# A change to a kernel

A Trainium2 kernel in raw Bass. Each change is traced through the code before it is run; then its result is given, and at the end why.

## The inputs

From the reference program:

~~~python
kernel_name = 'mk_adj_preln_d2_adj_r2_13f6dd'
~~~

The reference program's inputs, by name, type and shape:

~~~text
x: float32 [2048, 512]
adj: float32 [2048, 2048]
L0_gnn_adj_scaling_factor: float32 []
L0_gnn_weight: float32 [512, 512]
L0_gnn_wgt_alpha: float32 []
L0_gnn_act_alpha: float32 []
L0_gnn_act_alpha2: float32 []
~~~

## The kernel

This version passes the check below. Parts that the changes do not touch are left out, as marked.

~~~python
import numpy as np
import concourse.bass as bass
from concourse import mybir
from contextlib import ExitStack
P = 128
N = 2048
D = 512
T = N // P
KD = D // P
W = N // 2
B = W // P
UNITS = 2 * T
PAIR = 2 * N
ACT_LEVELS = 2 ** 4 - 1
WGT_LEVELS = 2 ** 3 - 1
SA = 256.0
SG = 256.0
SZ = 32.0
GROUPS = (0, 4, 10, T)
MAGIC = 1.5 * 2.0 ** 23
EPS = 1e-5
SPILL = 7
def gnn_kernel(nc, x, adj, adj_scale, weight, wgt_alpha, act_alpha, act_alpha2, out):
    f32, f16 = mybir.dt.float32, mybir.dt.float16
    ALU, ACT = mybir.AluOpType, mybir.ActivationFunctionType
    ds = bass.ds
    ctx = ExitStack()
    with ctx:
        def sb(name, cols, dt=f32):
            return ctx.enter_context(nc.sbuf_tensor(name, [P, cols], dt))
        def pb(name, cols, dt=f32):
            return ctx.enter_context(nc.psum_tensor(name, [P, cols], dt))
        def sem(name):
            return ctx.enter_context(nc.semaphore(name))
        z_dram = nc.dram_tensor("z_spill", [T - SPILL, P, 2 * D], f16, kind="Internal").ap()
        at = sb("at", T * PAIR, f16)
        feat = sb("feat", T * D)
        featp = feat[:, :].bitcast(f16)
        small = sb("small", T * D, f16)
# ... lines 40 to 44 left out
        mean_of = sb("mean_of", P)
        scal = sb("scal", 4)
        rec = sb("rec", 4)
        cst = sb("cst", 8)
        c_act, c_sup, c_out, c_wgt = cst[:, 0:1], cst[:, 1:2], cst[:, 2:3], cst[:, 3:4]
        pos_magic, neg_magic, b_wgt = cst[:, 4:5], cst[:, 5:6], cst[:, 6:7]
        st = sb("st", 4 * 6)
        mv = sb("mv", T * 2)
        mv3 = mv[:, :].rearrange("p (t two) -> p t two", two=2)
# ... lines 54 to 56 left out
        var = sb("var", 2 * T)
        inv = sb("inv", 2 * T)
# ... lines 59 to 62 left out
        rd = sb("rd", T)
        shift = sb("shift", T)
        cz = sb("cz", T)
        wstat = sb("wstat", 4)
        neg_mean = wstat[:, 2:3]
        def late(tile, off, cols, dt):
            v = at[:, tile * PAIR + off:tile * PAIR + off + cols * (2 if dt == f32 else 1)]
            return v.bitcast(f32) if dt == f32 else v
        acc = late(15, 0, N, f32)
        w_raw = late(14, 0, KD * D, f32)
        w_int = late(13, 0, KD * D, f16)
        hq = [late(13, 2048 + 1024 * k, 2 * D, f16) for k in range(2)]
        xq = [late(12, 2048 * k, 2 * D, f32) for k in range(2)]
        sq = [late(11, 2048 * k, 2 * D, f32) for k in range(2)]
        hT = [late(10, 1024 * k, 2 * D, f16) for k in range(2)]
        ps_t = [pb(f"ps_t{k}", W, f16) for k in range(2)]
# ... lines 79 to 81 left out
        ps_m = pb("ps_m", D)
        def t_bank(q, part):
            return ps_t[part][:, :] if q % 2 == 0 else ps_uh[:, part * W:(part + 1) * W]
        def sup_banks(m):
            return ps_u if m % 2 == 0 else ps_p
        scal_in = sem("scal_in")
        w_in = sem("w_in")
        x_in = [sem(f"x_in{n}") for n in range(T // 2)]
        a_arr = [sem(f"a_arr{k}") for k in range(4)]
        x1_stored = sem("x1_stored")
# ... lines 92 to 98 left out
        var_ready = sem("var_ready")
        sd_ready = sem("sd_ready")
        wst_ready = sem("wst_ready")
        neg_mean_ready = sem("neg_mean_ready")
        wst_ps = sem("wst_ps")
        w_scaled = sem("w_scaled")
        w_clipped = sem("w_clipped")
        w_ready = sem("w_ready")
        c_wgt_ready = sem("c_wgt_ready")
        shift_ready = sem("shift_ready")
        xn_ready = sem("xn_ready")
        xq_ready = sem("xq_ready")
        hq_ready = sem("hq_ready")
        hT_ps = sem("hT_ps")
        hT_ready = sem("hT_ready")
        sup_ps = sem("sup_ps")
        sup_out = sem("sup_out")
        sup_clamped = sem("sup_clamped")
        sq_ready = sem("sq_ready")
# ... lines 118 to 126 left out
        prod_free = sem("prod_free")
# ... lines 128 to 141 left out
        def unit_in(k):
            return a_in[:, k * W:(k + 1) * W]
        def part(k, lo):
            return split[:, (2 * k + lo) * W:(2 * k + lo + 1) * W]
        def at_half(r, lo, h):
            return at[:, ds(r * PAIR + lo * N + h * W, W)]
        def at_block(r, lo, j):
            return at[:, ds(r * PAIR + lo * N + j * P, P)]
        def g_part(t, lo):
            return featp[:, ds(t * 2 * D + lo * D, D)]
        def z_part(j, lo):
            if j < SPILL:
                return small[:, (2 * j + lo) * D:(2 * j + lo + 1) * D]
            return g_part(j - SPILL, lo)
        @block.sync
        def _(sp):
            def load_x(n):
                sp.dma_start(feat3[:, 2 * n:2 * n + 2, :], x_tiles[:, 2 * n:2 * n + 2, :]).then_inc(x_in[n], 16)
            load_x(0)
            sp.dma_start(w_raw.rearrange("p (k d) -> p k d", d=D),
                         weight.rearrange("(k p) d -> p k d", p=P)).then_inc(w_in, 16)
            load_x(1)
            for n, v in enumerate((adj_scale, wgt_alpha, act_alpha, act_alpha2)):
                sp.dma_start(scal[:, n:n + 1], v.partition_broadcast(P)).then_inc(scal_in, 16)
            for n in range(2, T // 2):
                load_x(n)
            def rows(lot, k):
                sp.dma_start(unit_in(k), adj[ds((2 * lot + k // 2) * P, P), (k % 2) * W:(k % 2 + 1) * W])\
                  .then_inc(a_arr[k], 16)
# ... lines 171 to 178 left out
            def store_x1(n, t, k):
                sp.wait_ge(prod_free, 2 + t + k)
                if not (isinstance(n, int) and n == 0):
                    sp.wait_ge(x1_stored, 16 * n)
                sp.dma_start(out_tiles[:, ds(t, k), :], feat3[:, ds(t, k), :]).then_inc(x1_stored, 16)
            store_x1(0, 0, 4)
            store_x1(1, 4, 4)
            def columns(lot, k):
                sp.dma_start(unit_in(k).rearrange("p (j c) -> p j c", c=P),
                             adj_cols[:, (k % 2) * B:(k % 2 + 1) * B, ds((2 * lot + k // 2) * P, P)])\
                  .then_inc(a_arr[k], 16)
# ... lines 190 to 196 left out
            def spill(m, n):
                sp.wait_ge(prod_free, 18 + m + 1)
                sp.dma_start(z_dram[ds(m - SPILL, 1), :, :].rearrange("a p d -> p (a d)"),
                             tmpp[:, n * 2 * D:(n + 1) * 2 * D]).then_inc(z_stored[n], 16)
            def sum_lot(c, last, spills):
                for k in range(4):
                    if not last:
                        sp.wait_ge(slo, 4 * c + k + 1)
                        columns(c + 1, k)
                    if spills and k == 1:
                        spill(2 * c - 1, 1)
                if spills:
                    spill(2 * c, 0)
# ... lines 210 to 215 left out
            for k in range(T - SPILL):
                m = SPILL + k
                sp.wait_ge(half_used, UNITS - 1 if k < B else UNITS)
                sp.wait_ge(z_stored[m % 2], 16 * ((m - SPILL) // 2 + 1))
                sp.dma_start(featp[:, k * 2 * D:(k + 1) * 2 * D], z_dram[k]).then_inc(z_back[k], 16)
            def load_x1(t, n):
                sp.dma_start(a_in[:, n * D:(n + 1) * D], out[ds(t * P, P), :]).then_inc(x1_back[n], 16)
            def store_out(t, n):
                sp.wait_ge(prod_free, 34 + t + 1)
                sp.dma_start(out[ds(t * P, P), :], a_in[:, (2 + n) * D:(3 + n) * D]).then_inc(out_stored[n], 16)
            sp.wait_ge(slo, UNITS)
# ... lines 227 to 238 left out
        def _(pool):
            nc.gpsimd.memset(mean_of[:, :], 1.0 / P).then_inc(consts, 1)
            nc.gpsimd.memset(ident[:, :], 0.0).then_inc(consts, 1)
            pool.wait_ge(consts, 2)
            nc.gpsimd.affine_select(out=ident[:, :], in_=ident[:, :], compare_op=ALU.not_equal, fill=1.0,
                                    base=0, pattern=[[-1, P]], channel_multiplier=1).then_inc(consts, 1)
            def accumulate(lot, k, first):
                half = acc[:, (k % 2) * W:(k % 2 + 1) * W]
                pool.wait_ge(a_arr[k], 16 * (lot + 1))
                if first and k < 2:
                    nc.gpsimd.tensor_scalar(half, unit_in(k), 0.0, 1.0, ALU.add, ALU.mult).then_inc(acc_done, 1)
                else:
                    pool.wait_ge(acc_done, 4 * lot + k - 1)
                    nc.gpsimd.tensor_tensor(half, half, unit_in(k), ALU.add).then_inc(acc_done, 1)
            pool.wait_ge(w_clipped, 1)
            nc.gpsimd.tensor_scalar(w_raw, w_raw, MAGIC, 1.0, ALU.add, ALU.mult).then_inc(w_ready, 1)
            pool.wait_ge(w_ready, 1)
            nc.gpsimd.tensor_scalar(w_int, w_raw, -MAGIC, 1.0, ALU.add, ALU.mult).then_inc(w_ready, 1)
            for n in range(T // 2):
                pool.wait_ge(sup_clamped, n + 1)
                nc.gpsimd.tensor_scalar(small[:, 2 * n * D:2 * (n + 1) * D], sq[n % 2], -MAGIC, 1.0,
                                        ALU.add, ALU.mult).then_inc(sq_ready, 1)
                if 2 <= n < 6:
                    accumulate(0, n - 2, True)
            with pool.Fori(1, UNITS // 4) as lot:
                for k in range(4):
                    accumulate(lot, k, False)
        @block.scalar
        def _(act):
            def root(n, a, b):
                act.wait_ge(var_ready, n)
                nc.scalar.activation(nt1[:, a:b] if isinstance(a, int) else nt1[:, ds(a, b)],
                                     var[:, a:b] if isinstance(a, int) else var[:, ds(a, b)],
                                     ACT.Sqrt).then_inc(sd_ready, 1)
            act.wait_ge(w_in, 16)
            nc.scalar.activation(w_int, w_raw, ACT.Copy, accum_out=wstat[:, 0:1]).then_inc(wst_ready, 1)
            act.wait_ge(wst_ps, 1)
            nc.scalar.activation(neg_mean, ps_m[:, 0:1], ACT.Copy, scale=-1.0 / (KD * D)).then_inc(neg_mean_ready, 1)
            act.wait_ge(neg_mean_ready, 1)
            nc.scalar.activation(w_int, w_raw, ACT.Square, bias=neg_mean,
                                 accum_out=wstat[:, 1:2]).then_inc(wst_ready, 1)
            root(1, GROUPS[0], GROUPS[1])
            root(2, T, T + 1)
            def hi_rows(u, q, lot):
                act.wait_ge(a_arr[q % 4], 16 * (lot + 1))
                if not (isinstance(u, int) and u < 2):
                    act.wait_ge(thi_ps, u - 1)
                    act.wait_ge(lo_ready, u - 1)
                nc.scalar.activation(part(q % 2, 0), unit_in(q % 4), ACT.Copy, scale=SA,
                                     accum_out=rowsum[:, ds(u, 1)]).then_inc(hi_ready, 1)
            def hi_columns(u, r, q):
                act.wait_ge(thi_ps, u + 1)
                nc.scalar.activation(at_half(r, 0, q % 2), t_bank(q, 0), ACT.Copy).then_inc(athi, 1)
            def normalise(n):
                if n == 0 or 2 * n in GROUPS:
                    act.wait_ge(shift_ready, 1 + GROUPS.index(2 * n))
                if n >= 2:
                    act.wait_ge(hq_ready, n - 1)
                nc.scalar.activation(xq[n % 2][:, 0:D], feat[:, 2 * n * D:(2 * n + 1) * D], ACT.Identity,
                                     bias=shift[:, 2 * n:2 * n + 1],
                                     scale=rd[:, 2 * n:2 * n + 1]).then_inc(xn_ready, 1)
            normalise(0)
            act.wait_ge(c_wgt_ready, 1)
            nc.scalar.activation(w_raw, w_raw, ACT.Identity, bias=b_wgt, scale=c_wgt).then_inc(w_scaled, 1)
            root(3, GROUPS[1], GROUPS[2])
            normalise(1)
            for n in range(T // 2 + 2):
                if n < T // 2:
                    if n == 3:
                        root(4, GROUPS[2], GROUPS[3])
                    act.wait_ge(xq_ready, n + 1)
                    if n >= 2:
                        act.wait_ge(hT_ps, n - 1)
                    nc.scalar.activation(hq[n % 2], xq[n % 2], ACT.Relu, bias=neg_magic).then_inc(hq_ready, 1)
                    if n + 2 < T // 2:
                        normalise(n + 2)
                if 1 <= n <= T // 2:
                    m = n - 1
                    act.wait_ge(hT_ps, m + 1)
                    if m >= 2:
                        act.wait_ge(sup_ps, m - 1)
                    nc.scalar.activation(hT[m % 2], ps_t[m % 2][:, :], ACT.Copy).then_inc(hT_ready, 1)
                if n in (6, 7):
                    hi_rows(n - 6, n - 6, 0)
                if n >= 2:
                    m = n - 2
                    act.wait_ge(sup_ps, m + 1)
                    if m >= 2:
                        act.wait_ge(sq_ready, m - 1)
                    nc.scalar.activation(sq[m % 2], sup_banks(m)[:, :], ACT.Identity,
                                         bias=pos_magic, scale=c_sup).then_inc(sup_out, 1)
                if n == T // 2:
                    hi_columns(0, 0, 0)
            with act.Fori(0, (UNITS - 4) // 4) as b:
                for q in range(4):
                    u = 4 * b + q + 2
                    hi_rows(u, q + 2, b + (q + 2) // 4)
                    hi_columns(u - 1, 2 * b + (q + 1) // 2, q + 1)
            for u in (UNITS - 2, UNITS - 1):
                hi_rows(u, u % 4, u // 4)
                if u == UNITS - 1:
                    act.wait_ge(col_ps, 1)
                hi_columns(u - 1, (u - 1) // 2, u - 1)
            hi_columns(UNITS - 1, T - 1, 1)
            root(5, 0, T + 8)
            def g_hi(first, stored, tiles):
                act.wait_ge(x1_stored, stored)
                for n in range(tiles):
                    act.wait_ge(gt_ready, first + n + 1)
                    nc.scalar.activation(g_part(first + n, 0), tmp[:, (n % 2) * D:(n % 2 + 1) * D],
                                         ACT.Relu).then_inc(ghi, 1)
            def sum_hi(c, k):
                v = 4 * c + k
                act.wait_ge(sum_ready, v + 1)
                if not (isinstance(c, int) and v < 2):
                    act.wait_ge(half_used, v - 1)
                nc.scalar.activation(part(k % 2, 0), unit_in(k), ACT.Copy).then_inc(shi, 1)
            g_hi(0, 16, 4)
            root(6, T + 8, T + 10)
# ... lines 358 to 365 left out
            def z_hi(m, k, spilled):
                act.wait_ge(half_used, 2 * m + 2)
                if spilled == 2:
                    act.wait_ge(z_stored[k], 8 * (m - SPILL - 1 + k))
                dst = tmpp[:, k * 2 * D:k * 2 * D + D] if spilled else small[:, ds(m * 2 * D, D)]
                nc.scalar.activation(dst, ps_p[:, k * D:(k + 1) * D], ACT.Copy,
                                     scale=cz[:, ds(m, 1)]).then_inc(zhi, 1)
            def act_sums(c, first, spilled):
                if not first:
                    sum_hi(c, 0)
                    sum_hi(c, 1)
                    z_hi(2 * c - 1, 1, spilled)
                sum_hi(c, 2)
                sum_hi(c, 3)
                z_hi(2 * c, 0, spilled)
# ... lines 381 to 388 left out
        def _(dve):
            count = [0]
            def link(ins):
                count[0] += 1
                ins.then_inc(chain, 1)
                dve.wait_ge(chain, count[0])
            def link_at(base, ins):
                ins.then_inc(chain, 1)
                dve.wait_ge(chain, base + 1)
                return base + 1
            def newton(n, a, w, base, extra=None):
                s = (lambda t: t[:, ds(a, w)])
                dve.wait_ge(sd_ready, n)
                base = link_at(base, nc.vector.reciprocal(s(inv), s(nt1)))
                base = link_at(base, nc.vector.tensor_tensor(s(nt2), s(inv), s(inv), ALU.mult))
                base = link_at(base, nc.vector.tensor_tensor(s(nt2), s(nt2), s(var), ALU.mult))
                base = link_at(base, nc.vector.tensor_scalar(s(nt2), s(nt2), -0.5, 1.5, ALU.mult, ALU.add))
                return link_at(base, nc.vector.tensor_tensor(s(inv), s(inv), s(nt2), ALU.mult))
            link(nc.vector.memset(pos_magic, MAGIC))
            nc.vector.memset(neg_magic, -MAGIC).then_inc(prod_free, 2)
            def row_stats(n):
                dve.wait_ge(x_in[n], 16)
                for t in (2 * n, 2 * n + 1):
                    last = nc.vector.bn_stats(st[:, 6 * (t % 4):6 * (t % 4) + 6], feat[:, t * D:(t + 1) * D])
                link(last)
                for t in (2 * n, 2 * n + 1):
                    last = nc.vector.bn_aggr(mv[:, 2 * t:2 * t + 2], st[:, 6 * (t % 4):6 * (t % 4) + 6])
                link(last)
            def group_var(a, b):
                nc.vector.tensor_scalar(var[:, a:b], mv3[:, a:b, 1], EPS, None, ALU.add).then_inc(var_ready, 1)
            def group_scale(n, a, b):
                count[0] = newton(n, a, b - a, count[0])
                link(nc.vector.tensor_scalar(rd[:, a:b], inv[:, a:b], c_act, None, ALU.mult))
                nc.vector.scalar_tensor_tensor(shift[:, a:b], mv3[:, a:b, 0], -1.0, rd[:, a:b],
                                               ALU.mult, ALU.mult).then_inc(shift_ready, 1)
            def quantise(n):
                if n >= 2:
                    dve.wait_ge(hq_ready, n - 1)
                t = 2 * n + 1
                link(nc.vector.tensor_scalar(xq[n % 2][:, D:2 * D], feat[:, t * D:(t + 1) * D],
                                             mv[:, 2 * t:2 * t + 1], rd[:, t:t + 1], ALU.subtract, ALU.mult))
                dve.wait_ge(xn_ready, n + 1)
                nc.vector.tensor_scalar(xq[n % 2], xq[n % 2], float(ACT_LEVELS), MAGIC, ALU.min, ALU.add)\
                  .then_inc(xq_ready, 1)
            def clip_support(m):
                dve.wait_ge(sup_out, m + 1)
                nc.vector.tensor_scalar(sq[m % 2], sq[m % 2], MAGIC, MAGIC + ACT_LEVELS, ALU.max, ALU.min)\
                  .then_inc(sup_clamped, 1)
            row_stats(0)
            row_stats(1)
            group_var(GROUPS[0], GROUPS[1])
            dve.wait_ge(scal_in, 64)
            link(nc.vector.reciprocal(rec[:, :], scal[:, :]))
            nc.vector.tensor_scalar(c_act, rec[:, 2:3], float(ACT_LEVELS), None, ALU.mult)
            link(nc.vector.tensor_scalar(c_sup, scal[:, 2:3], scal[:, 1:2], 1.0 / WGT_LEVELS, ALU.mult, ALU.mult))
            nc.vector.tensor_scalar(c_sup, c_sup, rec[:, 3:4], None, ALU.mult)
            link(nc.vector.tensor_scalar(c_out, rec[:, 0:1], scal[:, 0:1], scal[:, 3:4], ALU.mult, ALU.mult))
            link(nc.vector.tensor_scalar(c_out, c_out, 1.0 / (ACT_LEVELS * SA), None, ALU.mult))
            row_stats(2)
            dve.wait_ge(wst_ps, 2)
            nc.vector.tensor_scalar(var[:, T:T + 1], ps_m[:, 1:2], float(P) / float(D * D - 1), None, ALU.mult)\
              .then_inc(var_ready, 1)
            group_scale(1, GROUPS[0], GROUPS[1])
            dve.wait_ge(var_ready, 2)
            count[0] = newton(2, T, 1, count[0])
            link(nc.vector.tensor_scalar(c_wgt, inv[:, T:T + 1], rec[:, 1:2], float(WGT_LEVELS), ALU.mult, ALU.mult))
            nc.vector.tensor_scalar(b_wgt, neg_mean, c_wgt, None, ALU.mult).then_inc(c_wgt_ready, 1)
            quantise(0)
            row_stats(3)
            row_stats(4)
            group_var(GROUPS[1], GROUPS[2])
            dve.wait_ge(w_scaled, 1)
            nc.vector.tensor_scalar(w_raw, w_raw, float(WGT_LEVELS), -float(WGT_LEVELS),
                                    ALU.min, ALU.max).then_inc(w_clipped, 1)
            quantise(1)
            row_stats(5)
            group_scale(3, GROUPS[1], GROUPS[2])
            quantise(2)
            row_stats(6)
            quantise(3)
            row_stats(7)
            group_var(GROUPS[2], GROUPS[3])
            clip_support(0)
            quantise(4)
            group_scale(4, GROUPS[2], GROUPS[3])
            clip_support(1)
            for n in range(5, T // 2):
                quantise(n)
                clip_support(n - 3)
            clip_support(T // 2 - 3)
            clip_support(T // 2 - 2)
            def lo_rows(u, q):
                dve.wait_ge(hi_ready, u + 1)
                if not (isinstance(u, int) and u < 2):
                    dve.wait_ge(tlo_ps, u - 1)
                nc.vector.scalar_tensor_tensor(part(q % 2, 1), unit_in(q % 4), SA, part(q % 2, 0),
                                               ALU.mult, ALU.subtract).then_inc(lo_ready, 1)
            def lo_columns(u, r, q):
                dve.wait_ge(tlo_ps, u + 1)
                nc.vector.tensor_copy(at_half(r, 1, q % 2), t_bank(q, 1)).then_inc(atlo, 1)
            def x1_tile(r, bank, base):
                dve.wait_ge(prod_done, r + 1)
                xr = feat[:, ds(r * D, D)]
                nc.vector.scalar_tensor_tensor(xr, bank, c_out, xr, ALU.mult, ALU.add).then_inc(prod_free, 1)
                dve.wait_ge(prod_free, r + 3)
                nc.vector.memset(pause[:, :], 0.0)
                base = link_at(base, nc.vector.bn_stats(st[:, 0:6], xr))
                nc.vector.memset(pause[:, :], 0.0)
                base = link_at(base, nc.vector.bn_aggr(agg[:, :], st[:, 0:6]))
                nc.vector.tensor_copy(mean[:, ds(r, 1)], agg[:, 0:1])
                return link_at(base, nc.vector.tensor_scalar(var[:, ds(T + r, 1)], agg[:, 1:2], EPS, None, ALU.add))
            PER_TILE = 3
            def dve_rows(b, base):
                for q in range(4):
                    u = 4 * b + q + 2
                    lo_rows(u, q + 2)
                    lo_columns(u - 1, 2 * b + (q + 1) // 2, q + 1)
                    if q == 1 and not isinstance(b, int):
                        x1_tile(b - 1, ps_p[:, ds(((b - 1) % 2) * D, D)], base)
            lo_rows(0, 0)
            lo_rows(1, 1)
            lo_columns(0, 0, 0)
            clip_support(T // 2 - 1)
            dve_rows(0, None)
            base = count[0]
# ... lines 514 to 531 left out
            count[0] = x1_tile(T // 2 - 1, ps_p[:, D:2 * D], count[0])
            nc.vector.memset(pause[:, :], 0.0).then_inc(var_ready, 1)
            count[0] = newton(5, 0, T + 8, count[0])
            link(nc.vector.tensor_tensor(inv[:, 0:T], inv[:, 0:T], mask[:, :], ALU.mult))
            link(nc.vector.tensor_scalar(cz[:, :], inv[:, 0:T], 0.5 * SZ / (SA * SG), None, ALU.mult))
            link(nc.vector.scalar_tensor_tensor(rd[:, 0:8], inv[:, T:T + 8], SG, inv[:, 0:8], ALU.mult, ALU.mult))
            def g_tiles(first, tiles):
                for a in range(0, tiles, 2):
                    for n in range(2):
# ... lines 541 to 543 left out
                        nc.vector.tensor_scalar(tmp[:, n * D:(n + 1) * D], feat[:, ds(t * D, D)],
                                                mean[:, ds(t, 1)], rd[:, ds(t, 1)],
                                                ALU.subtract, ALU.mult).then_inc(gt_ready, 1)
                    for n in range(2):
                        t = first + a + n
                        dve.wait_ge(ghi, t + 1)
                        nc.vector.scalar_tensor_tensor(g_part(t, 1), tmp[:, n * D:(n + 1) * D], 0.0, g_part(t, 0),
                                                       ALU.max, ALU.subtract).then_inc(g_ready, 1)
            def x1_pair(k, base):
                r = 2 * k + 8
                for n in range(2):
                    base = x1_tile(r + n, ps_p[:, n * D:(n + 1) * D], base)
                nc.vector.memset(pause[:, :], 0.0).then_inc(var_ready, 1)
                base = newton(6 + k, T + r, 2, base)
                return link_at(base, nc.vector.scalar_tensor_tensor(
                    rd[:, ds(r, 2)], inv[:, ds(T + r, 2)], SG, inv[:, ds(r, 2)], ALU.mult, ALU.mult))
            PER_PAIR = 12
            def sum_unit(c, k, diag_half, base):
# ... lines 562 to 567 left out
                if h == diag_half:
                    base = link_at(base, last)
                    diag = a_in[:, ds(k * W + (i - B * h) * P, P)]
                    last = nc.vector.scalar_tensor_tensor(diag, ident[:, :], 2 * SA, diag, ALU.mult, ALU.add)
                last.then_inc(sum_ready, 1)
                return base
            def sum_lo(c, k):
                dve.wait_ge(shi, 4 * c + k + 1)
                nc.vector.tensor_tensor(part(k % 2, 1), unit_in(k), part(k % 2, 0), ALU.subtract).then_inc(slo, 1)
            g_tiles(0, 4)
            base = x1_pair(0, count[0])
# ... lines 579 to 591 left out
            def z_lo(m, k, spilled):
                dve.wait_ge(zhi, m + 1)
                if spilled:
                    hi, lo = tmpp[:, k * 2 * D:k * 2 * D + D], tmpp[:, k * 2 * D + D:(k + 1) * 2 * D]
                else:
                    hi, lo = small[:, ds(m * 2 * D, D)], small[:, ds(m * 2 * D + D, D)]
                nc.vector.scalar_tensor_tensor(lo, ps_p[:, k * D:(k + 1) * D], cz[:, ds(m, 1)], hi,
                                               ALU.mult, ALU.subtract).then_inc(prod_free, 1)
            def dve_sums(c, first, spilled, diag_half, base):
                if not first:
# ... lines 602 to 613 left out
            PER_LOT = 6
# ... lines 615 to 621 left out
            def out_tile(c, n):
                t = 2 * c + n
                dve.wait_ge(y_done, t + 1)
                dve.wait_ge(x1_back[n], 16 * (c + 1))
                if not (isinstance(c, int) and c == 0):
                    dve.wait_ge(out_stored[n], 16 * c)
                nc.vector.scalar_tensor_tensor(a_in[:, (2 + n) * D:(3 + n) * D], ps_p[:, n * D:(n + 1) * D],
                                               1.0 / (SA * SZ), a_in[:, n * D:(n + 1) * D],
                                               ALU.mult, ALU.add).then_inc(prod_free, 1)
            for n in range(2):
                out_tile(0, n)
# ... lines 633 to 635 left out
        @block.tensor
        def _(pe):
            pe.wait_ge(consts, 3)
            for n in range(2):
                pe.wait_ge(wst_ready, n + 1)
                nc.tensor.matmul(ps_m[:, n:n + 1], mean_of[:, :], wstat[:, n:n + 1], start=True, stop=True)\
                  .then_inc(wst_ps, 1)
            def support(m):
                pe.wait_ge(hT_ready, m + 1)
                if m >= 2:
                    pe.wait_ge(sup_out, m - 1)
                ps = sup_banks(m)
                for t in range(2):
                    for k in range(KD):
                        last = nc.tensor.matmul(ps[:, t * D:(t + 1) * D],
                                                hT[m % 2][:, (t * KD + k) * P:(t * KD + k + 1) * P],
                                                w_int[:, k * D:(k + 1) * D], start=(k == 0), stop=(k == KD - 1))
                last.then_inc(sup_ps, 1)
            for n in range(T // 2):
                pe.wait_ge(hq_ready, n + 1)
                if n >= 2:
                    pe.wait_ge(hT_ready, n - 1)
                for k in range(2 * KD):
                    last = nc.tensor.transpose(ps_t[n % 2][:, k * P:(k + 1) * P], hq[n % 2][:, k * P:(k + 1) * P],
                                               ident[:, :])
                last.then_inc(hT_ps, 1)
                if n == 0:
                    pe.wait_ge(w_ready, 2)
                else:
                    support(n - 1)
            def turn(u, q):
                for lo, ready, freed, done in ((0, hi_ready, athi, thi_ps), (1, lo_ready, atlo, tlo_ps)):
                    pe.wait_ge(ready, u + 1)
                    if not (isinstance(u, int) and u < 2):
                        pe.wait_ge(freed, u - 1)
                    for k in range(B):
                        last = nc.tensor.transpose(t_bank(q, lo)[:, k * P:(k + 1) * P],
                                                   part(q % 2, lo)[:, k * P:(k + 1) * P], ident[:, :])
                    last.then_inc(done, 1)
            pe.wait_ge(hT_ready, T // 2)
            turn(0, 0)
            support(T // 2 - 1)
            pe.wait_ge(sup_out, T // 2 - 1)
            turn(1, 1)
            pe.wait_ge(sup_out, T // 2)
            pe.wait_ge(sq_ready, T // 2)
            def layer0(r, bank, js):
                if js[0] == 0:
                    pe.wait_ge(prod_free, r + 1)
                    pe.wait_ge(athi, 2 * r + 2)
                    pe.wait_ge(atlo, 2 * r + 2)
                for j in js:
                    for lo in range(2):
                        last = nc.tensor.matmul(bank, at_block(r, lo, j),
                                                small[:, j * D:(j + 1) * D],
                                                start=(j == 0 and lo == 0), stop=(j == T - 1 and lo == 1))
                if js[-1] == T - 1:
                    last.then_inc(prod_done, 1)
            with pe.Fori(0, (UNITS - 4) // 4) as b:
                for q in range(4):
# ... lines 696 to 699 left out
            turn(UNITS - 1, 1)
            pe.wait_ge(acc_done, UNITS)
            for j in range(T):
                last = nc.tensor.matmul(ps_m[:, 8 + j:9 + j], acc[:, j * P:(j + 1) * P], mean_of[:, 0:1],
                                        start=True, stop=True)
            last.then_inc(col_ps, 1)
            layer0(T // 2 - 1, ps_p[:, D:2 * D], list(range(8, T)))
            with pe.Fori(T // 4, T // 2) as c:
                for k in range(2):
                    layer0(2 * c + k, ps_p[:, k * D:(k + 1) * D], list(range(T)))
            def second(c, k, first):
                v, i, n = 4 * c + k, 2 * c + k // 2, k // 2
                if k % 2 == 0:
                    pe.wait_ge(prod_free, T + 1 + i)
                pe.wait_ge(slo, v + 1)
                for b in range(B):
                    j = (k % 2) * B + b
                    if first:
                        pe.wait_ge(g_ready, j + 1)
                    for lo, g_lo in ((0, 0), (0, 1), (1, 0)):
                        last = nc.tensor.matmul(ps_p[:, n * D:(n + 1) * D], part(k % 2, lo)[:, b * P:(b + 1) * P],
                                                g_part(j, g_lo), start=(j == 0 and lo + g_lo == 0),
                                                stop=(j == T - 1 and lo == 1))
                last.then_inc(half_used, 1)
            for k in range(4):
                second(0, k, k < 2)
# ... lines 726 to 728 left out
            def third(c, n, first):
                i = 2 * c + n
                pe.wait_ge(prod_free, 2 * T + 1 + i)
                for j in range(T):
                    if first and j >= SPILL:
                        pe.wait_ge(z_back[j - SPILL], 16)
                    for lo, z_lo in ((0, 0), (0, 1), (1, 0)):
                        last = nc.tensor.matmul(ps_p[:, n * D:(n + 1) * D], at_block(i, lo, j), z_part(j, z_lo),
                                                start=(j == 0 and lo + z_lo == 0), stop=(j == T - 1 and lo == 1))
                last.then_inc(y_done, 1)
# ... lines 739 to 743 left out
_INS = ["x", "adj", "L0_gnn_adj_scaling_factor", "L0_gnn_weight", "L0_gnn_wgt_alpha", "L0_gnn_act_alpha",
        "L0_gnn_act_alpha2"]
def kernel(**inputs):
# ... lines 747 to 750 left out
    for name in _INS:
# ... lines 752 to 755 left out
        args.append(nc.dram_tensor(f"in_{name}", a.shape, mybir.dt.from_np(a.dtype), kind="ExternalInput").ap())
    args.append(nc.dram_tensor("out_0", (N, D), mybir.dt.float32, kind="ExternalOutput").ap())
# ... lines 758 to 761 left out
~~~

## The check

Each version is built for the chip and then run in the instruction-level simulator with its race detector on. The run must end, and the outputs must be finite and agree with the reference within bounds. A version can fail by a data race, a semaphore race, a deadlock, NaN or inf, wrong values, a read of memory that it has not written, or a refusal by the build. The simulator fills memory that was never written with NaN and refuses most reads of bytes that still belong to an earlier tile.

## Change 1, to the kernel above

~~~diff
--- before.py
+++ after.py
@@ -16,9 +16,10 @@
 SA = 256.0
 SG = 256.0
 SZ = 32.0
-GROUPS = (0, 4, 10, T)
+GROUPS = (0, 2, 6, 10, T)
 MAGIC = 1.5 * 2.0 ** 23
 EPS = 1e-5
+ACT_COPIES = 4
 SPILL = 7
 def gnn_kernel(nc, x, adj, adj_scale, weight, wgt_alpha, act_alpha, act_alpha2, out):
     f32, f16 = mybir.dt.float32, mybir.dt.float16
@@ -47,7 +48,7 @@
         rec = sb("rec", 4)
         cst = sb("cst", 8)
         c_act, c_sup, c_out, c_wgt = cst[:, 0:1], cst[:, 1:2], cst[:, 2:3], cst[:, 3:4]
-        pos_magic, neg_magic, b_wgt = cst[:, 4:5], cst[:, 5:6], cst[:, 6:7]
+        pos_magic, b_wgt = cst[:, 4:5], cst[:, 5:6]
         st = sb("st", 4 * 6)
         mv = sb("mv", T * 2)
         mv3 = mv[:, :].rearrange("p (t two) -> p t two", two=2)
@@ -64,7 +65,6 @@
         shift = sb("shift", T)
         cz = sb("cz", T)
         wstat = sb("wstat", 4)
-        neg_mean = wstat[:, 2:3]
         def late(tile, off, cols, dt):
             v = at[:, tile * PAIR + off:tile * PAIR + off + cols * (2 if dt == f32 else 1)]
             return v.bitcast(f32) if dt == f32 else v
@@ -85,7 +85,7 @@
         def sup_banks(m):
             return ps_u if m % 2 == 0 else ps_p
         scal_in = sem("scal_in")
-        w_in = sem("w_in")
+        w_in = [sem("w_in0"), sem("w_in1")]
         x_in = [sem(f"x_in{n}") for n in range(T // 2)]
         a_arr = [sem(f"a_arr{k}") for k in range(4)]
         x1_stored = sem("x1_stored")
@@ -99,10 +99,8 @@
         var_ready = sem("var_ready")
         sd_ready = sem("sd_ready")
         wst_ready = sem("wst_ready")
-        neg_mean_ready = sem("neg_mean_ready")
         wst_ps = sem("wst_ps")
         w_scaled = sem("w_scaled")
-        w_clipped = sem("w_clipped")
         w_ready = sem("w_ready")
         c_wgt_ready = sem("c_wgt_ready")
         shift_ready = sem("shift_ready")
@@ -157,9 +155,10 @@
         def _(sp):
             def load_x(n):
                 sp.dma_start(feat3[:, 2 * n:2 * n + 2, :], x_tiles[:, 2 * n:2 * n + 2, :]).then_inc(x_in[n], 16)
+            for h in range(2):
+                sp.dma_start(w_raw[:, 2 * h * D:2 * (h + 1) * D].rearrange("p (k d) -> p k d", d=D),
+                             weight.rearrange("(k p) d -> p k d", p=P)[:, 2 * h:2 * h + 2, :]).then_inc(w_in[h], 16)
             load_x(0)
-            sp.dma_start(w_raw.rearrange("p (k d) -> p k d", d=D),
-                         weight.rearrange("(k p) d -> p k d", p=P)).then_inc(w_in, 16)
             load_x(1)
             for n, v in enumerate((adj_scale, wgt_alpha, act_alpha, act_alpha2)):
                 sp.dma_start(scal[:, n:n + 1], v.partition_broadcast(P)).then_inc(scal_in, 16)
@@ -250,16 +249,25 @@
                 else:
                     pool.wait_ge(acc_done, 4 * lot + k - 1)
                     nc.gpsimd.tensor_tensor(half, half, unit_in(k), ALU.add).then_inc(acc_done, 1)
-            pool.wait_ge(w_clipped, 1)
-            nc.gpsimd.tensor_scalar(w_raw, w_raw, MAGIC, 1.0, ALU.add, ALU.mult).then_inc(w_ready, 1)
-            pool.wait_ge(w_ready, 1)
-            nc.gpsimd.tensor_scalar(w_int, w_raw, -MAGIC, 1.0, ALU.add, ALU.mult).then_inc(w_ready, 1)
+            def rows_out(n):
+                pool.wait_ge(xq_ready, n + 1)
+                if n >= 2:
+                    pool.wait_ge(hT_ps, n - 1)
+                nc.gpsimd.tensor_scalar(hq[n % 2], xq[n % 2], -MAGIC, 1.0, ALU.add, ALU.mult).then_inc(hq_ready, 1)
+            def support_out(m):
+                pool.wait_ge(sup_clamped, m + 1)
+                nc.gpsimd.tensor_scalar(small[:, 2 * m * D:2 * (m + 1) * D], sq[m % 2], -MAGIC, 1.0,
+                                        ALU.add, ALU.mult).then_inc(sq_ready, 1)
             for n in range(T // 2):
-                pool.wait_ge(sup_clamped, n + 1)
-                nc.gpsimd.tensor_scalar(small[:, 2 * n * D:2 * (n + 1) * D], sq[n % 2], -MAGIC, 1.0,
-                                        ALU.add, ALU.mult).then_inc(sq_ready, 1)
-                if 2 <= n < 6:
-                    accumulate(0, n - 2, True)
+                rows_out(n)
+                if n >= 3:
+                    support_out(n - 3)
+            for k in range(2):
+                accumulate(0, k, True)
+            for m in range(T // 2 - 3, T // 2):
+                support_out(m)
+            for k in (2, 3):
+                accumulate(0, k, True)
             with pool.Fori(1, UNITS // 4) as lot:
                 for k in range(4):
                     accumulate(lot, k, False)
@@ -270,15 +278,6 @@
                 nc.scalar.activation(nt1[:, a:b] if isinstance(a, int) else nt1[:, ds(a, b)],
                                      var[:, a:b] if isinstance(a, int) else var[:, ds(a, b)],
                                      ACT.Sqrt).then_inc(sd_ready, 1)
-            act.wait_ge(w_in, 16)
-            nc.scalar.activation(w_int, w_raw, ACT.Copy, accum_out=wstat[:, 0:1]).then_inc(wst_ready, 1)
-            act.wait_ge(wst_ps, 1)
-            nc.scalar.activation(neg_mean, ps_m[:, 0:1], ACT.Copy, scale=-1.0 / (KD * D)).then_inc(neg_mean_ready, 1)
-            act.wait_ge(neg_mean_ready, 1)
-            nc.scalar.activation(w_int, w_raw, ACT.Square, bias=neg_mean,
-                                 accum_out=wstat[:, 1:2]).then_inc(wst_ready, 1)
-            root(1, GROUPS[0], GROUPS[1])
-            root(2, T, T + 1)
             def hi_rows(u, q, lot):
                 act.wait_ge(a_arr[q % 4], 16 * (lot + 1))
                 if not (isinstance(u, int) and u < 2):
@@ -290,45 +289,44 @@
                 act.wait_ge(thi_ps, u + 1)
                 nc.scalar.activation(at_half(r, 0, q % 2), t_bank(q, 0), ACT.Copy).then_inc(athi, 1)
             def normalise(n):
-                if n == 0 or 2 * n in GROUPS:
-                    act.wait_ge(shift_ready, 1 + GROUPS.index(2 * n))
+                if 2 * n in GROUPS:
+                    g = GROUPS.index(2 * n)
+                    root(g + 1, GROUPS[g] + (g > 0), GROUPS[g + 1] + 1)
+                    act.wait_ge(shift_ready, g + 1)
                 if n >= 2:
                     act.wait_ge(hq_ready, n - 1)
-                nc.scalar.activation(xq[n % 2][:, 0:D], feat[:, 2 * n * D:(2 * n + 1) * D], ACT.Identity,
-                                     bias=shift[:, 2 * n:2 * n + 1],
-                                     scale=rd[:, 2 * n:2 * n + 1]).then_inc(xn_ready, 1)
+                for t in (2 * n, 2 * n + 1):
+                    last = nc.scalar.activation(xq[n % 2][:, (t % 2) * D:(t % 2 + 1) * D], feat[:, t * D:(t + 1) * D],
+                                                ACT.Relu, bias=shift[:, t:t + 1], scale=rd[:, t:t + 1])
+                last.then_inc(xn_ready, 1)
+            def copy_transposes(m):
+                act.wait_ge(hT_ps, m + 1)
+                if m >= 2:
+                    act.wait_ge(sup_ps, m - 1)
+                nc.scalar.activation(hT[m % 2], ps_t[m % 2][:, :], ACT.Copy).then_inc(hT_ready, 1)
+            def scale_support(m):
+                act.wait_ge(sup_ps, m + 1)
+                if m >= 2:
+                    act.wait_ge(sq_ready, m - 1)
+                nc.scalar.activation(sq[m % 2], sup_banks(m)[:, :], ACT.Identity,
+                                     bias=pos_magic, scale=c_sup).then_inc(sup_out, 1)
             normalise(0)
             act.wait_ge(c_wgt_ready, 1)
-            nc.scalar.activation(w_raw, w_raw, ACT.Identity, bias=b_wgt, scale=c_wgt).then_inc(w_scaled, 1)
-            root(3, GROUPS[1], GROUPS[2])
-            normalise(1)
-            for n in range(T // 2 + 2):
-                if n < T // 2:
-                    if n == 3:
-                        root(4, GROUPS[2], GROUPS[3])
-                    act.wait_ge(xq_ready, n + 1)
-                    if n >= 2:
-                        act.wait_ge(hT_ps, n - 1)
-                    nc.scalar.activation(hq[n % 2], xq[n % 2], ACT.Relu, bias=neg_magic).then_inc(hq_ready, 1)
-                    if n + 2 < T // 2:
-                        normalise(n + 2)
-                if 1 <= n <= T // 2:
-                    m = n - 1
-                    act.wait_ge(hT_ps, m + 1)
-                    if m >= 2:
-                        act.wait_ge(sup_ps, m - 1)
-                    nc.scalar.activation(hT[m % 2], ps_t[m % 2][:, :], ACT.Copy).then_inc(hT_ready, 1)
-                if n in (6, 7):
-                    hi_rows(n - 6, n - 6, 0)
-                if n >= 2:
-                    m = n - 2
-                    act.wait_ge(sup_ps, m + 1)
-                    if m >= 2:
-                        act.wait_ge(sq_ready, m - 1)
-                    nc.scalar.activation(sq[m % 2], sup_banks(m)[:, :], ACT.Identity,
-                                         bias=pos_magic, scale=c_sup).then_inc(sup_out, 1)
-                if n == T // 2:
-                    hi_columns(0, 0, 0)
+            for h in range(2):
+                half = w_raw[:, 2 * h * D:2 * (h + 1) * D]
+                nc.scalar.activation(half, half, ACT.Identity, bias=b_wgt, scale=c_wgt).then_inc(w_scaled, 1)
+            for n in range(1, T // 2):
+                normalise(n)
+                if 2 <= n < ACT_COPIES + 2:
+                    copy_transposes(n - 2)
+                if n >= 3:
+                    scale_support(n - 3)
+            hi_rows(0, 0, 0)
+            scale_support(T // 2 - 3)
+            hi_rows(1, 1, 0)
+            scale_support(T // 2 - 2)
+            hi_columns(0, 0, 0)
+            scale_support(T // 2 - 1)
             with act.Fori(0, (UNITS - 4) // 4) as b:
                 for q in range(4):
                     u = 4 * b + q + 2
@@ -404,8 +402,7 @@
                 base = link_at(base, nc.vector.tensor_tensor(s(nt2), s(nt2), s(var), ALU.mult))
                 base = link_at(base, nc.vector.tensor_scalar(s(nt2), s(nt2), -0.5, 1.5, ALU.mult, ALU.add))
                 return link_at(base, nc.vector.tensor_tensor(s(inv), s(inv), s(nt2), ALU.mult))
-            link(nc.vector.memset(pos_magic, MAGIC))
-            nc.vector.memset(neg_magic, -MAGIC).then_inc(prod_free, 2)
+            nc.vector.memset(pos_magic, MAGIC).then_inc(prod_free, 2)
             def row_stats(n):
                 dve.wait_ge(x_in[n], 16)
                 for t in (2 * n, 2 * n + 1):
@@ -415,27 +412,45 @@
                     last = nc.vector.bn_aggr(mv[:, 2 * t:2 * t + 2], st[:, 6 * (t % 4):6 * (t % 4) + 6])
                 link(last)
             def group_var(a, b):
-                nc.vector.tensor_scalar(var[:, a:b], mv3[:, a:b, 1], EPS, None, ALU.add).then_inc(var_ready, 1)
+                nc.vector.tensor_scalar(var[:, a + 1:b + 1], mv3[:, a:b, 1], EPS, None, ALU.add).then_inc(var_ready, 1)
             def group_scale(n, a, b):
-                count[0] = newton(n, a, b - a, count[0])
-                link(nc.vector.tensor_scalar(rd[:, a:b], inv[:, a:b], c_act, None, ALU.mult))
+                skip = 1 if a else 0
+                count[0] = newton(n, a + skip, b - a + 1 - skip, count[0])
+                link(nc.vector.tensor_scalar(rd[:, a:b], inv[:, a + 1:b + 1], c_act, None, ALU.mult))
                 nc.vector.scalar_tensor_tensor(shift[:, a:b], mv3[:, a:b, 0], -1.0, rd[:, a:b],
                                                ALU.mult, ALU.mult).then_inc(shift_ready, 1)
             def quantise(n):
-                if n >= 2:
-                    dve.wait_ge(hq_ready, n - 1)
-                t = 2 * n + 1
-                link(nc.vector.tensor_scalar(xq[n % 2][:, D:2 * D], feat[:, t * D:(t + 1) * D],
-                                             mv[:, 2 * t:2 * t + 1], rd[:, t:t + 1], ALU.subtract, ALU.mult))
                 dve.wait_ge(xn_ready, n + 1)
                 nc.vector.tensor_scalar(xq[n % 2], xq[n % 2], float(ACT_LEVELS), MAGIC, ALU.min, ALU.add)\
                   .then_inc(xq_ready, 1)
+            def copy_transposes(m):
+                dve.wait_ge(hT_ps, m + 1)
+                dve.wait_ge(sup_ps, m - 1)
+                nc.vector.tensor_copy(hT[m % 2], ps_t[m % 2][:, :]).then_inc(hT_ready, 1)
             def clip_support(m):
                 dve.wait_ge(sup_out, m + 1)
                 nc.vector.tensor_scalar(sq[m % 2], sq[m % 2], MAGIC, MAGIC + ACT_LEVELS, ALU.max, ALU.min)\
                   .then_inc(sup_clamped, 1)
+            def quantise_weights(h):
+                half = w_raw[:, 2 * h * D:2 * (h + 1) * D]
+                dve.wait_ge(w_scaled, h + 1)
+                link(nc.vector.tensor_scalar(half, half, MAGIC, MAGIC + WGT_LEVELS, ALU.add, ALU.min))
+                nc.vector.tensor_scalar(w_int[:, 2 * h * D:2 * (h + 1) * D], half, MAGIC - WGT_LEVELS, -MAGIC,
+                                        ALU.max, ALU.add).then_inc(w_ready, 1)
+            for k in range(KD):
+                if k % 2 == 0:
+                    dve.wait_ge(w_in[k // 2], 16)
+                last = nc.vector.bn_stats(st[:, 6 * k:6 * k + 6], w_raw[:, k * D:(k + 1) * D])
+            link(last)
+            nc.vector.bn_aggr(wstat[:, 0:2], st[:, 0:6 * KD]).then_inc(wst_ready, 1)
+            dve.wait_ge(wst_ready, 1)
+            dve.wait_ge(wst_ps, 1)
+            link(nc.vector.tensor_tensor(wstat[:, 2:3], wstat[:, 0:1], ps_m[:, 0:1], ALU.subtract))
+            nc.vector.scalar_tensor_tensor(wstat[:, 3:4], wstat[:, 2:3], wstat[:, 2:3], wstat[:, 1:2],
+                                           ALU.mult, ALU.add).then_inc(wst_ready, 1)
             row_stats(0)
-            row_stats(1)
+            dve.wait_ge(wst_ps, 2)
+            nc.vector.tensor_scalar(var[:, 0:1], ps_m[:, 1:2], float(D * D) / float(D * D - 1), None, ALU.mult)
             group_var(GROUPS[0], GROUPS[1])
             dve.wait_ge(scal_in, 64)
             link(nc.vector.reciprocal(rec[:, :], scal[:, :]))
@@ -444,39 +459,36 @@
             nc.vector.tensor_scalar(c_sup, c_sup, rec[:, 3:4], None, ALU.mult)
             link(nc.vector.tensor_scalar(c_out, rec[:, 0:1], scal[:, 0:1], scal[:, 3:4], ALU.mult, ALU.mult))
             link(nc.vector.tensor_scalar(c_out, c_out, 1.0 / (ACT_LEVELS * SA), None, ALU.mult))
+            group_scale(1, GROUPS[0], GROUPS[1])
+            link(nc.vector.tensor_scalar(c_wgt, inv[:, 0:1], rec[:, 1:2], float(WGT_LEVELS), ALU.mult, ALU.mult))
+            nc.vector.tensor_scalar(b_wgt, ps_m[:, 0:1], c_wgt, -1.0, ALU.mult, ALU.mult).then_inc(c_wgt_ready, 1)
+            row_stats(1)
+            quantise(0)
             row_stats(2)
-            dve.wait_ge(wst_ps, 2)
-            nc.vector.tensor_scalar(var[:, T:T + 1], ps_m[:, 1:2], float(P) / float(D * D - 1), None, ALU.mult)\
-              .then_inc(var_ready, 1)
-            group_scale(1, GROUPS[0], GROUPS[1])
-            dve.wait_ge(var_ready, 2)
-            count[0] = newton(2, T, 1, count[0])
-            link(nc.vector.tensor_scalar(c_wgt, inv[:, T:T + 1], rec[:, 1:2], float(WGT_LEVELS), ALU.mult, ALU.mult))
-            nc.vector.tensor_scalar(b_wgt, neg_mean, c_wgt, None, ALU.mult).then_inc(c_wgt_ready, 1)
-            quantise(0)
+            group_var(GROUPS[1], GROUPS[2])
+            quantise_weights(0)
+            group_scale(2, GROUPS[1], GROUPS[2])
+            quantise_weights(1)
             row_stats(3)
+            quantise(1)
             row_stats(4)
-            group_var(GROUPS[1], GROUPS[2])
-            dve.wait_ge(w_scaled, 1)
-            nc.vector.tensor_scalar(w_raw, w_raw, float(WGT_LEVELS), -float(WGT_LEVELS),
-                                    ALU.min, ALU.max).then_inc(w_clipped, 1)
-            quantise(1)
+            group_var(GROUPS[2], GROUPS[3])
+            quantise(2)
+            group_scale(3, GROUPS[2], GROUPS[3])
             row_stats(5)
-            group_scale(3, GROUPS[1], GROUPS[2])
-            quantise(2)
+            quantise(3)
             row_stats(6)
-            quantise(3)
-            row_stats(7)
-            group_var(GROUPS[2], GROUPS[3])
             clip_support(0)
             quantise(4)
-            group_scale(4, GROUPS[2], GROUPS[3])
+            row_stats(7)
+            group_var(GROUPS[3], GROUPS[4])
             clip_support(1)
-            for n in range(5, T // 2):
+            group_scale(4, GROUPS[3], GROUPS[4])
+            for n in range(ACT_COPIES + 1, T // 2):
                 quantise(n)
+                copy_transposes(n - 1)
                 clip_support(n - 3)
-            clip_support(T // 2 - 3)
-            clip_support(T // 2 - 2)
+            copy_transposes(T // 2 - 1)
             def lo_rows(u, q):
                 dve.wait_ge(hi_ready, u + 1)
                 if not (isinstance(u, int) and u < 2):
@@ -506,7 +518,9 @@
                     if q == 1 and not isinstance(b, int):
                         x1_tile(b - 1, ps_p[:, ds(((b - 1) % 2) * D, D)], base)
             lo_rows(0, 0)
+            clip_support(T // 2 - 3)
             lo_rows(1, 1)
+            clip_support(T // 2 - 2)
             lo_columns(0, 0, 0)
             clip_support(T // 2 - 1)
             dve_rows(0, None)
@@ -636,9 +650,9 @@
         @block.tensor
         def _(pe):
             pe.wait_ge(consts, 3)
-            for n in range(2):
+            for n, col in enumerate((0, 3)):
                 pe.wait_ge(wst_ready, n + 1)
-                nc.tensor.matmul(ps_m[:, n:n + 1], mean_of[:, :], wstat[:, n:n + 1], start=True, stop=True)\
+                nc.tensor.matmul(ps_m[:, n:n + 1], mean_of[:, :], wstat[:, col:col + 1], start=True, stop=True)\
                   .then_inc(wst_ps, 1)
             def support(m):
                 pe.wait_ge(hT_ready, m + 1)
~~~

### Trace

1. The diff, in order.
- `GROUPS = (0, 2, 6, 10, T)` gives four row groups instead of three; `ACT_COPIES = 4` is new.
- `neg_magic` and `neg_mean` go; `b_wgt` moves to `cst[:, 5:6]`. `w_in` becomes two semaphores; `neg_mean_ready` and `w_clipped` go.
- Sync: the weight arrives in two halves, ahead of x.
- Pool: it now writes `hq` (`hq_ready`); weight rounding leaves it; `support_out` and `accumulate` are reordered.
- Scalar: weight statistics go; `normalise` does both tiles with Relu and issues `root`; `copy_transposes` runs for m=0..3 only; the tail is reordered.
- Vector: weight statistics through `bn_stats`, var/inv indices shifted by one, `quantise_weights`, `copy_transposes` for m=4..7, clips moved.
- Tensor: the second statistics matmul reads `wstat[:, 3:4]`.

2. Weight load and statistics. Half h covers `w_raw` columns 2hD..2(h+1)D and weight k blocks 2h, 2h+1. Vector waits `w_in[k // 2]` at k=0 and k=2, fills `st` 0:24 (exactly `4 * 6` columns), links, and aggregates to `wstat[:, 0:2]`. Each partition has 2048 values. Tensor writes the overall mean to `ps_m[:, 0:1]`; Vector forms (mean_p − mean)² + var_p in `wstat[:, 3:4]`, and the second matmul averages it. The factor D²/(D²−1) gives the unbiased variance. The values agree with the removed formula.

3. Does the late read of `ps_m[:, 0:1]` for `b_wgt` survive the second matmul with `start=True` in that bank? The Trainium skill's PSUM page says such a matmul clears the bits, not the data. `wst_ps >= 2` orders the read after both writes, so no bank conflict arises either.

4. Group indices. g=0: `root(1, 0, 3)`, var[0] from the weight and var[1:3] from `group_var(0, 2)`. g=1: `root(2, 3, 7)` against `group_var(2, 6)` writing 3:7. g=2: 7:11. g=3: 11:17, inside `2 * T` = 32 columns. `newton` widths are 3, 4, 4, 6, matching. `rd[:, a:b]` reads `inv[:, a + 1:b + 1]`. `var_ready` and `sd_ready` each reach 4 before the later `root(5, ...)` and `newton(5, ...)`, as the removed 3+1 did. Statistics for tiles 2..5 (`row_stats(1)`, `(2)`) precede `group_var(2, 6)`; 3, 4 precede the third group; 5, 6, 7 precede the fourth.

5. Weight quantisation. `c_wgt_ready` orders Scalar's in-place scaling after every earlier Vector read of `w_raw`, those of `bn_stats`. Vector waits `w_scaled >= h+1`, adds MAGIC, clips to MAGIC+7, then MAGIC−7, then subtracts MAGIC. Rounding before clipping at integer bounds is the same. `w_ready` gets two increments from Vector, matching `pe.wait_ge(w_ready, 2)`.

6. Row path. Scalar writes both halves of `xq[n % 2]` after `hq_ready >= n-1`, which is Pool's read of n−2. Vector's min-and-add waits `xn_ready >= n+1`; Pool waits `xq_ready >= n+1`, and `hT_ps >= n-1` before it rewrites `hq[n % 2]`. Relu, then min 15, then rounding matches the old clamp. Pool operands are all SBUF. `pos_magic` is written first on Vector, long before `shift_ready`, which Scalar waits on; the Trainium skill gives Vector's queue as strict FIFO, and linked Vector work follows the memset. `prod_free` still starts at 2.

7. `hT_ready` had one incrementing engine. It now has two: Scalar,
`nc.scalar.activation(hT[m % 2], ps_t[m % 2][:, :], ACT.Copy).then_inc(hT_ready, 1)` for m=0..3, and Vector,
`nc.vector.tensor_copy(hT[m % 2], ps_t[m % 2][:, :]).then_inc(hT_ready, 1)` for m=4..7. Question: is Scalar's copy 3 always finished before Vector's copy 4 increments?
- Vector's copy 4 waits `hT_ps >= 5` and `sup_ps >= 3`.
- `hT_ps = 5` is the transposes of n=4. Tensor waits `hT_ready >= 3` there, so only copies 0..2 are needed.
- `sup_ps = 3` is `support(2)`, which waits `hT_ready >= 3`. Again copy 3 is not needed.
- Earlier on Vector: `clip_support(1)` waits `sup_out >= 2`, from Scalar at n=4. `group_scale(4, ...)` waits `sd_ready >= 4`, the root at the start of `normalise(5)`. `quantise(5)` waits `xn_ready >= 6`, the end of `normalise(5)`.
- Scalar at n=5 runs `normalise(5)`, then `copy_transposes(3)`, then `scale_support(2)`. Every wait of Vector before copy 4 is satisfied by work before copy 3. The first wait that implies copy 3 is `clip_support(2)` with `sup_out >= 3`, issued after Vector's copy 4.
- Pool supplies no such edge: `rows_out(4)` waits only for `xq_ready >= 5`, from Vector's `quantise(4)`, and `hT_ps >= 3`.

8. Consequence with numbers. After copies 0..2 the value is 3. Tensor, past the n=4 transposes, enters `support(3)` with `pe.wait_ge(hT_ready, 4)`. The increment to 4 may be Scalar's copy 3 or Vector's copy 4. If Vector's comes first, `support(3)` reads `hT[1]` before copy 3 has filled it. The transposes of n=5, also gated by `hT_ready >= 4`, could overwrite `ps_t[1]` while copy 3 reads it. In time both copies follow `normalise(5)`: Scalar begins its copy at once, Vector first does `quantise(5)`. Scalar may usually win, but no wait makes it so.

9. Later pairs. Copies 4..7 are all Vector's and in order. `support(4)` waits for 5; that count needs both copies 3 and 4, so it is met properly. The flaw sits at value 4.

10. Possible deadlock at the handover. Scalar's `normalise(5)` needs `shift_ready >= 4`; Vector gets there after `clip_support(1)`, needing `sup_out >= 2`, done at Scalar's n=4. Pool's `support_out(1)` needs clip 1, which precedes `group_scale(4)`. At n=7, Vector's `clip_support(4)` needs `scale_support(4)`, whose `sup_ps >= 5` needs copy 4 only. The tail: `support(7)` follows `turn(0, 0)`, which needs `hi_rows(0)` and `lo_rows(0, 0)`, both before the waits on it. No cycle is found.

11. Pool's tail: `accumulate(0, 2, True)` waits `acc_done >= 1`, given by k=0, and k=3 waits 2. `small` blocks are covered by `sup_clamped >= m+1`. Vector's f16 read of a PSUM bank is legal.

12. Ranking: values, indices and progress hold. The one fault is `hT_ready` at 4, an unordered pair of increments from two engines, either of which can satisfy Tensor's wait. A detector of unordered increments should report that whichever copy happens to land first; the data race is its consequence. The forecast is a semaphore race.

Verdict before the run: it fails with a semaphore race (chance of passing: 7 in 100).

### Result

The version failed with a semaphore race.

~~~text
SemaphoreRace: PE (I-2190) waits for semaphore $146 hT_ready >= 4, which can be met by Activation (I-517) (incremented it to 4) and also by DVE (I-1094) (incremented it to 5): on hardware the wait may pass after either.
~~~

## Trying a fix

Step 7 found this fault. Message: PE's `hT_ready >= 4` can be met by Activation's copy 3 or, out of turn, by DVE's copy 4, listed as the increment to 5. Vector must wait for copy 3's count before its own increment.

~~~diff
--- before.py
+++ after.py
@@ -427,4 +427,5 @@
                 dve.wait_ge(hT_ps, m + 1)
                 dve.wait_ge(sup_ps, m - 1)
+                dve.wait_ge(hT_ready, m)
                 nc.vector.tensor_copy(hT[m % 2], ps_t[m % 2][:, :]).then_inc(hT_ready, 1)
             def clip_support(m):
~~~

At m=4 the count of 4 can come only from Scalar's copies 0 to 3, so Vector's increment follows all of them; for m=5 to 7 the wait counts Vector's earlier copies. The new risk is a deadlock, but copy 3 needs `shift_ready >= 4`, `hT_ps >= 4` and `sup_ps >= 2`, all available without copy 4. A second fault hidden behind the first, likely in left-out buffer layouts, remains possible but less likely than a pass. Chance of passing: 88 in 100.

The patched version passed the check.

The run confirms that the added wait clears the report and shows no further fault; the patched version was not run on a chip. It cures the fault: at m=4 the count of 4 needs Scalar's copy 3. It gives up any overlap of copies 3 and 4 across the two engines. At m=5 to 7 the same line only makes Vector wait for its own earlier copies.

## Why change 1 failed

An increment that a wait did not count is safe if it is ordered after that wait, or after the increments that the wait counted. Copy 4 had neither order, as the detector's report bears out. In the passing kernel Scalar alone incremented `hT_ready`, in its queue order.

A chip could be harmed: the transposes of n=5 could write `ps_t[1]` under Scalar's read, a bank collision by the Trainium skill's PSUM page. That order was not run.

The trace in hindsight. Step 7 decided it: it followed each wait ahead of Vector's copy 4 and found none that implies copy 3. Step 8 then named the exact wait. Step 10 is false in "whose `sup_ps >= 5` needs copy 4 only": `support(4)` waits for `hT_ready >= 5`, thus copies 0 to 4, and for `sup_out >= 3`. Its finding of no cycle stands, since Scalar issues copy 3 and `scale_support(2)` at n=5, ahead of `scale_support(4)` at n=7. The pass of the patched version supports the closures on values, group indices and progress in the simulator.

To carry over. When part of a series of increments moves to a second engine under one semaphore, take each wait that counts the old engine's increments and check that every increment of the new engine that it does not count is ordered after that wait, or after the increments that the wait counts.
